# Compressed interaction network over gathered embeddings with a dense top network

A Trainium2 kernel in raw Bass, and a series of changes to it. Each change is traced through the code, then its result is given.

The kernel scores 1024 rows in eight batch tiles of 128; each tile walks its 16 embedding dimensions in four chunks of 40 steps. GpSimd gathers the embeddings and adds partial products, the tensor engine transposes and multiplies, the scalar engine empties PSUM and rounds high parts into F32R, and the vector engine makes pair products, low remainders and multiply-adds. The sync engine moves `x0` and `x2` through DRAM scratch. Layer 0 of the next chunk and the tail of the previous batch tile are interleaved with layer 1, after a prologue that prepares the first chunks. Counting semaphores order every hand-over between engines.

## The inputs

The reference program's inputs, by name, type and shape:

~~~text
dense_ctx: float32 [1024, 16]
ids: int32 [1024, 39]
tbl_0: float32 [125000, 16]
tbl_1: float32 [12500, 16]
tbl_2: float32 [125000, 16]
tbl_3: float32 [125000, 16]
tbl_4: float32 [1250, 16]
tbl_5: float32 [1000, 16]
tbl_6: float32 [1250, 16]
tbl_7: float32 [125000, 16]
tbl_8: float32 [1000, 16]
tbl_9: float32 [1250, 16]
tbl_10: float32 [1000, 16]
tbl_11: float32 [125000, 16]
tbl_12: float32 [125000, 16]
tbl_13: float32 [1000, 16]
tbl_14: float32 [125000, 16]
tbl_15: float32 [125000, 16]
tbl_16: float32 [1250, 16]
tbl_17: float32 [125000, 16]
tbl_18: float32 [1000, 16]
tbl_19: float32 [12500, 16]
tbl_20: float32 [125000, 16]
tbl_21: float32 [125000, 16]
tbl_22: float32 [12500, 16]
tbl_23: float32 [125000, 16]
tbl_24: float32 [1250, 16]
tbl_25: float32 [12500, 16]
tbl_26: float32 [1000, 16]
tbl_27: float32 [1000, 16]
tbl_28: float32 [12500, 16]
tbl_29: float32 [1000, 16]
tbl_30: float32 [1250, 16]
tbl_31: float32 [12500, 16]
tbl_32: float32 [1250, 16]
tbl_33: float32 [1000, 16]
tbl_34: float32 [1000, 16]
tbl_35: float32 [12500, 16]
tbl_36: float32 [1000, 16]
tbl_37: float32 [125000, 16]
tbl_38: float32 [1250, 16]
W_top1: float32 [400, 512]
b_top1: float32 [512]
W_top2: float32 [512, 256]
b_top2: float32 [256]
W_top3: float32 [256, 1]
L0_rec_W0: float32 [128, 1521]
L0_rec_b0: float32 [128]
L0_rec_W1: float32 [128, 4992]
L0_rec_b1: float32 [128]
L0_rec_W2: float32 [128, 4992]
L0_rec_b2: float32 [128]
~~~

## The kernel

This version passes the check below.

~~~python
import concourse.bass as bass
from concourse import mybir
from contextlib import ExitStack
F32 = mybir.dt.float32
F32R = mybir.dt.float32r
I32 = mybir.dt.int32
ALU = mybir.AluOpType
ACT = mybir.ActivationFunctionType
AX = mybir.AxisListType
P = 128
B = 1024
F = 39
D = 16
H = 128
BT = B // P
DC = 4
CH = D // DC
SHIFTS = (F + 1) // 2
SPT = 3
T0 = -(-SHIFTS // SPT)
FX = F + SHIFTS - 1
JB = 4
NB = -(-F // JB)
BANK_ORDER = (0, 1, 2, 9, 3, 4, 5, 6, 7, 8)
ACT_STEPS = (1, 4, 6, 9)
DVE_STEPS = tuple(s for s in range(NB) if s not in ACT_STEPS)
NA, ND1 = len(ACT_STEPS), len(DVE_STEPS)
PROD_SLOTS = NA
P_SLOTS = 2
B_SLOTS = 4
X2_SLOTS = 2
NG = P // 8
JX = F + 1
GU = NG + 5
TOP1, TOP2, ND = 512, 256, 16
SLOTS = DC * NB
EVERY = 5
S_PAIR, S_HI, S_LO, S_MM = -4, -3, -2, 2
S_X1, S_XL = 34, 35
S_X0, S_X0_OUT = 28, (29, 35, 37)
S_FIELDS = 20
G_AT = {((20 + 4 * g) // SLOTS, (20 + 4 * g) % SLOTS): g for g in range(NG)}
DENSE_AT = (2, 4)
W2_AT = {(2, 11 + 2 * n): n for n in range(13)}
TOP1_AT, TOP2_AT, TOP3_AT = (3, 3), (3, 13), (3, 18)
DIAG_AT = {(2, 2 + 7 * r): r for r in range(4)}
DIAG_PARTS = (1, 3)
GATHERS = 3
EARLY = 5
EARLY_FIELDS = GATHERS * EARLY
def fields(k):
    return min(JB, F - JB * k)
MACS_TO = [sum(fields(BANK_ORDER[s]) for s in DVE_STEPS[:n + 1]) for n in range(ND1)]
MACS = MACS_TO[-1]
def due(c, s, start):
    for ahead in (1, 2):
        t, off = divmod(s - (ahead - 1) * SLOTS - start, EVERY)
        if off == 0 and 0 <= t < T0:
            return c + ahead, t
    return None
def transposed_bank_order():
    order = {}
    for c in range(CH):
        steps = [((S_PAIR + EVERY * t) % SLOTS, "pair", t) for t in range(T0)] + [(S_X0, "x0", 0)]
        steps += [(s, "diag", r) for (cc, s), r in DIAG_AT.items() if cc == c]
        for _, kind, n in sorted(steps):
            order[c, kind, n] = len(order)
    return order
TR_ORDER = transposed_bank_order()
TR_PER_ITER = len(TR_ORDER)
def cin_tower(nc, dense_ctx, ids, tables, W_top1, b_top1, W_top2, b_top2, W_top3,
              W0, b0, W1, b1, W2, b2, out):
    x0_dram = nc.dram_tensor("x0_scratch", (FX, DC * P), F32, kind="Internal").ap()
    x2_dram = nc.dram_tensor("x2_scratch", (P * D, H), F32, kind="Internal").ap()
    ctx = ExitStack()
    with ctx:
        def sb(name, shape, dt=F32):
            return ctx.enter_context(nc.sbuf_tensor(name, shape, dt))
        def pb(name):
            return ctx.enter_context(nc.psum_tensor(name, [P, 512], F32))
        def sem(name):
            return ctx.enter_context(nc.semaphore(name))
        ident = sb("ident", [P, P])
        mask = sb("mask", [P, 8])
        ids_sb = sb("ids_sb", [P, F], I32)
        e_land = sb("e_land", [P, F, D])
        e_tr = sb("e_tr", [P, D, F])
        e_sc = sb("e_sc", [P, D, F])
        x0c = sb("x0c", [F, DC * P])
        x0a = sb("x0a", [SPT * F, DC * P])
        x0s = sb("x0s", [P, B_SLOTS, DC * P])
        x0bd = sb("x0bd", [F, P, D])
        pairs_hi = sb("pairs_hi", [SPT * F, P_SLOTS, 512], F32R)
        pairs_lo = sb("pairs_lo", [SPT * F, P_SLOTS, 512], F32R)
        w0s = x0s[:, :, :].rearrange("p n c -> p (n c)")[:, 0:SHIFTS * F]
        w0hi = sb("w0hi", [SPT * F, T0, H], F32R)
        w0lo = sb("w0lo", [SPT * F, T0, H], F32R)
        x1f = sb("x1f", [P, 512])
        x1hi = sb("x1hi", [P, CH, 512], F32R)
        x1lo = sb("x1lo", [P, CH, 512], F32R)
        z0part = sb("z0part", [P, CH, P])
        w1hi = sb("w1hi", [P, F * H], F32R)
        w1lo = sb("w1lo", [P, F * H], F32R)
        w2T = sb("w2T", [P, F, H])
        prods = sb("prods", [P, PROD_SLOTS, JB * H])
        acc = sb("acc", [P, 2, 2, H])
        psum4 = sb("psum4", [P, JB * H])
        psum2 = sb("psum2", [P, 2 * H])
        total = sb("total", [P, 2 * H])
        x2t = sb("x2t", [P, X2_SLOTS, H])
        x2g = sb("x2g", [P, NG, H])
        diag = sb("diag", [P, NG, 8, JX])
        gram = sb("gram", [P, JX, P])
        w1raw = gram[:, :, :].rearrange("p j b -> p (j b)")
        w2raw = diag[:, :, :, :].rearrange("p g b j -> p (g b j)")
        W0N = (FX + 1) * F
        w0x = w2raw[:, 0:W0N]
        w0y = w2raw[:, W0N:2 * W0N]
        b0c = sb("b0c", [P, 1])
        b1rep = sb("b1rep", [P, H])
        b2c = sb("b2c", [P, 1])
        b2sum = sb("b2sum", [P, 1])
        bt1 = sb("bt1", [P, TOP1 // P])
        bt2 = sb("bt2", [P, TOP2 // P])
        wt1 = sb("wt1", [P, 3, TOP1])
        wt1d = sb("wt1d", [ND, TOP1])
        wt2 = sb("wt2", [P, TOP1 // P, TOP2])
        wt3 = sb("wt3", [P, TOP2 // P])
        z0T = sb("z0T", [P, P])
        z2T = sb("z2T", [P, P])
        dn = sb("dn", [P, ND])
        dnT = sb("dnT", [ND, P])
        h1T = sb("h1T", [P, TOP1 // P, P])
        h2T = sb("h2T", [P, TOP2 // P, P])
        y_sb = sb("y_sb", [1, P])
        yd = [pb("yd0"), pb("yd1")]
        ya = [pb("ya0"), pb("ya1")]
        tr = [pb("tr0"), pb("tr1")]
        l0 = pb("l0")
        tail = pb("tail")
        consts_done = sem("consts_done")
        w0_loaded = sem("w0_loaded")
        w1_loaded = sem("w1_loaded")
        w2_loaded = sem("w2_loaded")
        small_loaded = sem("small_loaded")
        w0_summed = sem("w0_summed")
        wtr = sem("wtr")
        w_hi = sem("w_hi")
        w_lo = sem("w_lo")
        setup_done = sem("setup_done")
        ids_loaded = sem("ids_loaded")
        gathered = sem("gathered")
        e_copied = sem("e_copied")
        x0_tr = sem("x0_tr")
        x0_out = sem("x0_out")
        x0_stored = sem("x0_stored")
        a_loaded = sem("a_loaded")
        b_loaded = [sem(f"b_loaded{n}") for n in range(B_SLOTS)]
        pairs_made = sem("pairs_made")
        diag_tr = sem("diag_tr")
        pairs_rounded = sem("pairs_rounded")
        pairs_split = sem("pairs_split")
        diag_made = sem("diag_made")
        l0_mm = sem("l0_mm")
        x1_out = sem("x1_out")
        x1_split = sem("x1_split")
        z0_done = sem("z0_done")
        yd_ready = sem("yd_ready")
        ya_ready = sem("ya_ready")
        macs = sem("macs")
        prods_ready = sem("prods_ready")
        prods_added = sem("prods_added")
        folded = sem("folded")
        x2_ready = sem("x2_ready")
        x2_stored = [sem(f"x2_stored{n}") for n in range(X2_SLOTS)]
        x2_loaded = [sem("x2_loaded0"), sem("x2_loaded1")]
        dense_loaded = sem("dense_loaded")
        tail_ready = sem("tail_ready")
        tail_done = sem("tail_done")
        y_free = sem("y_free")
        idle_banks = (tail, tr[0], tr[1], l0)
        block = ctx.enter_context(nc.Block())
        def wait(eng, s, value):
            if not isinstance(value, int) or value > 0:
                eng.wait_ge(s, value)
        def iterations(eng, body, ends=1):
            body(0)
            with eng.Fori(1, BT - ends) as i:
                body(i)
            for i in range(BT - ends, BT):
                body(i)
        def first(i):
            return isinstance(i, int) and i == 0
        def last(i):
            return isinstance(i, int) and i == BT - 1
        def more(i, n):
            return not isinstance(i, int) or i + n < BT
        def tr_bank(c, kind, n):
            return tr[(T0 + 3 + TR_ORDER[c, kind, n]) % 2]
        def due_here(i, c, s, start):
            tile = due(c, s, start)
            return None if tile is None or (last(i) and tile[0] >= CH) else tile
        def pair_step(c, t):
            return c - 1 if S_PAIR + EVERY * t >= 0 else c - 2
        def wait_tr_free(eng, i, c, kind, n):
            before = TR_ORDER[c, kind, n] - 2
            ago = 1 if before < 0 else 0
            cc, kk, nn = next(key for key, use in TR_ORDER.items() if use == before + ago * TR_PER_ITER)
            cc -= ago * CH
            if kk == "pair":
                of = cc + 1 if S_PAIR + EVERY * nn >= 0 else cc + 2
                wait(eng, pairs_split, i * (CH * T0) + (of * T0 + nn + 1))
            elif kk == "x0":
                wait(eng, x0_out, i * (3 * CH) + ((cc + 2) * 3 + 2))
            else:
                wait(eng, diag_made, i * 4 + nn + 1)
        def rows(t):
            return (min(SHIFTS, SPT * (t + 1)) - SPT * t) * F
        @block.sync
        def _(sp):
            def ahead_of_wait(*values):
                for v in values:
                    if not isinstance(v, int):
                        sp.lower_val(v)
                return values
            def load_ids(b):
                row, reads = ahead_of_wait(b * P, b * (16 * F))
                wait(sp, gathered, reads)
                sp.dma_start(ids_sb[:, :], ids[bass.ds(row, P), :]).then_inc(ids_loaded, 16)
            load_ids(0)
            w0v = W0.rearrange("h (a k) -> h a k", k=F)
            w0xv = w0x[:, 0:FX * F].rearrange("p (a k) -> p a k", k=FX)
            sp.dma_start(w0xv[:, :, 0:F], w0v).then_inc(w0_loaded, 16)
            sp.dma_start(w0xv[:, :, F:FX], w0v[:, :, 0:FX - F]).then_inc(w0_loaded, 16)
            sp.dma_start(w0y[:, 0:F * F], W0).then_inc(w0_loaded, 16)
            sp.dma_start(w0y[:, F * F:FX * F], W0[:, 0:(FX - F) * F]).then_inc(w0_loaded, 16)
            sp.dma_start(w1raw[:, 0:F * H], W1).then_inc(w1_loaded, 16)
            with nc.allow_non_contiguous_dma(reason="biases and the last layer's weights, once"):
                sp.dma_start(b0c[:, :], b0.rearrange("(p o) -> p o", o=1)).then_inc(small_loaded, 16)
                sp.dma_start(b1rep[:, :], b1.rearrange("(o h) -> o h", o=1).to_broadcast([P, H])).then_inc(small_loaded, 16)
                sp.dma_start(b2c[:, :], b2.rearrange("(p o) -> p o", o=1)).then_inc(small_loaded, 16)
                sp.dma_start(bt1[:, :], b_top1.rearrange("(m p) -> p m", p=P)).then_inc(small_loaded, 16)
                sp.dma_start(bt2[:, :], b_top2.rearrange("(m p) -> p m", p=P)).then_inc(small_loaded, 16)
                sp.dma_start(wt3[:, :], W_top3.rearrange("(m p) o -> p (m o)", p=P)).then_inc(small_loaded, 16)
            sp.dma_start(wt1[:, :, :], W_top1[0:3 * H, :].rearrange("(k p) n -> p k n", p=P)).then_inc(small_loaded, 16)
            sp.dma_start(wt1d[:, :], W_top1[3 * H:3 * H + ND, :]).then_inc(small_loaded, 16)
            sp.dma_start(wt2[:, :, :], W_top2.rearrange("(k p) n -> p k n", p=P)).then_inc(small_loaded, 16)
            sp.wait_ge(w0_summed, SHIFTS)
            sp.dma_start(w2raw[:, 0:F * H], W2).then_inc(w2_loaded, 16)
            x2_rows = x2_dram.rearrange("(b d) k -> b d k", d=D)
            def load_dense(k):
                sp.dma_start(dn[:, :], dense_ctx[bass.ds(k * P, P), :]).then_inc(dense_loaded, 16)
            def store_y(k):
                sp.dma_start(out[bass.ds(k * P, P), :].rearrange("b o -> o b"), y_sb[:, :]).then_inc(y_free, 16)
            def store_x0(i, c):
                q = i * CH + c
                copied, made = ahead_of_wait(i * (3 * CH) + (c * 3 + 1), i * (CH * T0) + c * T0)
                wait(sp, pairs_made, made)
                wait(sp, x0_out, copied)
                sp.dma_start(x0_dram[0:F, :], x0c[:, :]).then_inc(x0_stored, 16)
                sp.dma_start(x0_dram[F:FX, :], x0c[0:FX - F, :]).then_inc(x0_stored, 16)
            def load_x0a(i, c):
                stores, = ahead_of_wait(i * (32 * CH) + (c + 1) * 32)
                wait(sp, x0_stored, stores)
                sp.dma_start(x0a[:, :], bass.AP(tensor=x0_dram.tensor, offset=x0_dram.offset,
                                                ap=[[0, SPT], [DC * P, F], [1, DC * P]])).then_inc(a_loaded, 16)
            def load_x0s(i, c, t):
                m = c * T0 + t
                made, = ahead_of_wait(i * (CH * T0) + (m - B_SLOTS + 1))
                wait(sp, pairs_made, made)
                slot = m % B_SLOTS
                sp.dma_start(x0s[0:rows(t), slot, :],
                             bass.AP(tensor=x0_dram.tensor, offset=x0_dram.offset + SPT * t * DC * P,
                                     ap=[[DC * P, rows(t) // F], [DC * P, F], [1, DC * P]])).then_inc(b_loaded[slot], 16)
            load_ids(1)
            sp.wait_ge(wtr, 2)
            store_x0(0, 0)
            load_x0a(0, 0)
            for t in range(T0):
                load_x0s(0, 0, t)
            store_x0(0, 1)
            load_x0a(0, 1)
            for t in range(B_SLOTS):
                load_x0s(0, 1, t)
            def body(i):
                if not first(i):
                    load_dense(i - 1)
                for u in range(D):
                    if u == D - EARLY - 1 and more(i, 2):
                        load_ids(i + 2)
                    c, dd = divmod(u, DC)
                    if dd < 2 and not (last(i) and c == CH - 1):
                        for t in ((4, 5), (6,))[dd]:
                            load_x0s(i, c + 1, t)
                    if dd == 2 and not (last(i) and c >= CH - 2):
                        store_x0(i, c + 2)
                        load_x0a(i, c + 2)
                        for t in range(B_SLOTS):
                            load_x0s(i, c + 2, t)
                    loads, tiles = ahead_of_wait(i * 16, i * D + u + 1)
                    if u == 0 and not first(i):
                        wait(sp, x2_loaded[0], loads)
                        wait(sp, x2_loaded[1], loads)
                    wait(sp, x2_ready, tiles)
                    sp.dma_start(x2_rows[:, u, :], x2t[:, u % X2_SLOTS, :]).then_inc(x2_stored[u % X2_SLOTS], 16)
                stores, uses = ahead_of_wait((i + 1) * (16 * D // X2_SLOTS), i * GU)
                for n in range(X2_SLOTS):
                    wait(sp, x2_stored[n], stores)
                if not first(i):
                    wait(sp, tail_done, uses)
                for n in range(2):
                    half = slice(n * NG // 2, (n + 1) * NG // 2)
                    sp.dma_start(x2g[:, half, :], x2_dram.rearrange("(g r) k -> r g k", r=P)[:, half, :])\
                        .then_inc(x2_loaded[n], 16)
                if not first(i):
                    store_y(i - 1)
            iterations(sp, body, ends=2)
            load_dense(BT - 1)
            sp.wait_ge(tail_done, BT * GU)
            store_y(BT - 1)
            sp.wait_ge(y_free, 16 * (BT + 1))
        @block.gpsimd
        def _(pool):
            pool.memset(y_sb[:, :], 0.0).then_inc(y_free, 16)
            pool.memset(ident[:, :], 0.0).then_inc(consts_done, 1)
            pool.memset(mask[:, :], 1.0).then_inc(consts_done, 1)
            pool.wait_ge(consts_done, 2)
            pool.affine_select(out=ident[:, :], in_=ident[:, :], compare_op=ALU.not_equal, fill=1.0,
                               base=0, pattern=[[-1, P]], channel_multiplier=1).then_inc(consts_done, 1)
            pool.affine_select(out=mask[:, :], in_=mask[:, :], compare_op=ALU.is_ge, fill=0.0,
                               base=0, pattern=[[-D, 8]], channel_multiplier=1).then_inc(consts_done, 1)
            pool.wait_ge(consts_done, 4)
            pool.affine_select(out=mask[:, :], in_=mask[:, :], compare_op=ALU.is_ge, fill=0.0,
                               base=D - 1, pattern=[[D, 8]], channel_multiplier=-1).then_inc(consts_done, 1)
            def gather(f):
                pool.indirect_dma_start(out=e_land[:, f, :], out_offset=None, in_=tables[f],
                                        in_offset=bass.IndirectOffsetOnAxis(ap=ids_sb[:, f:f + 1], axis=0),
                                        ).then_inc(gathered, 16)
            pool.wait_ge(ids_loaded, 16)
            for f in range(F):
                gather(f)
            pool.wait_ge(ids_loaded, 32)
            pool.wait_ge(e_copied, 1)
            for f in range(EARLY_FIELDS):
                gather(f)
            def add_banks(i, u):
                for e in range(NA - 1):
                    wait(pool, prods_ready, i * (D * NA) + (u * NA + e + 2))
                    wait(pool, prods_added, i * (D * (NA - 1)) + (u * (NA - 1) + e))
                    left = prods[:, 0, :] if e == 0 else psum4[:, :]
                    pool.tensor_tensor(psum4[:, :], left, prods[:, e + 1, :], ALU.add).then_inc(prods_added, 1)
            def finish_tile(i, u):
                wait(pool, prods_added, i * (D * (NA - 1)) + ((u + 1) * (NA - 1)))
                pool.tensor_tensor(psum2[:, :], psum4[:, 0:2 * H], psum4[:, 2 * H:4 * H], ALU.add).then_inc(folded, 1)
                wait(pool, folded, i * (2 * D) + (2 * u + 1))
                wait(pool, macs, i * (D * MACS) + (u + 1) * MACS)
                pool.tensor_tensor(total[:, :], psum2[:, :], acc[:, u % 2, :, :].rearrange("p m h -> p (m h)"),
                                   ALU.add).then_inc(folded, 1)
                wait(pool, folded, i * (2 * D) + (2 * u + 2))
                wait(pool, x2_stored[u % X2_SLOTS], (i * (D // X2_SLOTS) + u // X2_SLOTS) * 16)
                pool.tensor_tensor(x2t[:, u % X2_SLOTS, :], total[:, 0:H], total[:, H:2 * H], ALU.add).then_inc(x2_ready, 1)
            def body(i):
                for u in range(D):
                    if u == D - EARLY and more(i, 2):
                        wait(pool, ids_loaded, (i + 3) * 16)
                        wait(pool, e_copied, i + 2)
                    add_banks(i, u)
                    if u >= D - EARLY and more(i, 2):
                        for n in range(GATHERS):
                            gather((u - D + EARLY) * GATHERS + n)
                    if more(i, 1):
                        for f in range(EARLY_FIELDS + u * GATHERS, min(EARLY_FIELDS + (u + 1) * GATHERS, F)):
                            gather(f)
                    finish_tile(i, u)
            iterations(pool, body, ends=2)
        @block.tensor
        def _(pe):
            pe.wait_ge(consts_done, 3)
            banks = yd + ya
            n = 0
            def transpose_weights(raw, cols, count):
                nonlocal n
                for g in range(0, count, 4):
                    if n >= 4:
                        if n - 4 < 2 + NB:
                            pe.wait_ge(w_lo, n - 3)
                        else:
                            pe.wait_ge(w_hi, n - 3)
                    for t in range(g, min(g + 4, count)):
                        m = cols(t)
                        ins = pe.transpose(banks[n % 4][0:m.stop - m.start, (t - g) * P:(t - g + 1) * P],
                                           raw[:, m], ident[:, :])
                    ins.then_inc(wtr, 1)
                    n += 1
            pe.wait_ge(w0_summed, SHIFTS)
            transpose_weights(w0s, lambda t: slice(SPT * F * t, SPT * F * t + rows(t)), T0)
            pe.wait_ge(w1_loaded, 16)
            transpose_weights(w1raw, lambda t: slice(H * t, H * t + H), F)
            pe.wait_ge(w2_loaded, 16)
            transpose_weights(w2raw, lambda t: slice(H * t, H * t + H), F)
            def x0_transpose_waits(i, c):
                wait_tr_free(pe, i, c - 2, "x0", 0)
                wait(pe, e_copied, i + (1 + c // CH))
            def diag_transpose_waits(i, r):
                wait(pe, x0_out, i * (3 * CH) + (3 * CH - 1))
                wait_tr_free(pe, i, 2, "diag", r)
            def x0_transpose(c, bank):
                for d in range(DC):
                    ins = pe.transpose(bank[0:F, d * P:(d + 1) * P], e_tr[:, (c % CH) * DC + d, :], ident[:, :])
                ins.then_inc(x0_tr, 1)
            def layer0(i, c, t):
                q = i * CH + c
                if t == 0:
                    wait(pe, x1_out, q * 2)
                    wait(pe, x1_split, q * 2 - 1)
                wait(pe, pairs_split, q * T0 + (t + 1))
                slot = (c * T0 + t) % P_SLOTS
                hi, lo = pairs_hi[0:rows(t), slot, :], pairs_lo[0:rows(t), slot, :]
                whi, wlo = w0hi[0:rows(t), t, :], w0lo[0:rows(t), t, :]
                pe.matmul(l0[:, :], lhsT=whi, rhs=hi, start=(t == 0), stop=False)
                pe.matmul(l0[:, :], lhsT=wlo, rhs=hi, start=False, stop=False)
                pe.matmul(l0[:, :], lhsT=whi, rhs=lo, start=False, stop=(t == T0 - 1)).then_inc(l0_mm, 1)
            def diag_transpose(i, r):
                bank = tr_bank(2, "diag", r)
                for g in range(4):
                    rows_bd = x0bd[:, (4 * r + g) * 8:(4 * r + g + 1) * 8, :].rearrange("p b d -> p (b d)")
                    ins = pe.transpose(bank[:, g * F:(g + 1) * F], rows_bd, ident[0:F, 0:F])
                ins.then_inc(diag_tr, 1)
            def layer1_bank(i, c, s):
                dd, step = divmod(s, NB)
                k, u = BANK_ORDER[step], c * DC + dd
                if s == 0:
                    wait(pe, x1_split, (i * CH + c) * 2 + 1)
                cols = slice(k * JB * H, (k * JB + fields(k)) * H)
                n = fields(k) * H
                if step in DVE_STEPS:
                    g = u * ND1 + DVE_STEPS.index(step)
                    uu, e = divmod(g - 2, ND1)
                    wait(pe, macs, i * (D * MACS) + (uu * MACS + MACS_TO[e]))
                    bank, ready = yd[g % 2], yd_ready
                else:
                    g = u * NA + ACT_STEPS.index(step)
                    wait(pe, prods_ready, i * (D * NA) + (g - 1))
                    bank, ready = ya[g % 2], ya_ready
                hi = x1hi[:, c, dd * P:(dd + 1) * P]
                lo = x1lo[:, c, dd * P:(dd + 1) * P]
                pe.matmul(bank[:, 0:n], lhsT=hi, rhs=w1hi[:, cols], start=True, stop=False)
                pe.matmul(bank[:, 0:n], lhsT=hi, rhs=w1lo[:, cols], start=False, stop=False)
                pe.matmul(bank[:, 0:n], lhsT=lo, rhs=w1hi[:, cols], start=False, stop=True).then_inc(ready, 1)
            def group(k, g, banks=(tail,)):
                if g % (NG // 2) == 0:
                    wait(pe, x2_loaded[2 * g // NG], (k + 1) * 16)
                if g == 0:
                    wait(pe, diag_made, (k + 1) * 4)
                    wait(pe, setup_done, 1)
                if g >= len(banks):
                    wait(pe, tail_done, k * GU + (g - len(banks) + 1))
                pe.matmul(banks[g % len(banks)][:, 0:8 * JX], lhsT=x2g[:, g, :],
                          rhs=diag[:, g, :, :].rearrange("p b j -> p (b j)"),
                          start=True, stop=True).then_inc(tail_ready, 1)
            def dense_transpose(k):
                wait(pe, dense_loaded, (k + 1) * 16)
                wait(pe, tail_done, k * GU + NG)
                pe.transpose(tail[0:ND, 0:P], dn[:, :], ident[:, :]).then_inc(tail_ready, 1)
            def layer2(k, n):
                if n == 0:
                    wait(pe, tail_done, k * GU + NG + 1)
                for j in range(3 * n, 3 * n + 3):
                    ins = pe.matmul(tail[:, 0:P], lhsT=w2T[:, j, :], rhs=gram[:, j, :],
                                    start=(j == 0), stop=(j == F - 1))
                if n == F // 3 - 1:
                    ins.then_inc(tail_ready, 1)
            def top1(k):
                wait(pe, z0_done, k + 1)
                wait(pe, tail_done, k * GU + NG + 2)
                for m in range(TOP1 // P):
                    cols = slice(m * P, (m + 1) * P)
                    pe.matmul(tail[:, cols], lhsT=wt1[:, 0, cols], rhs=z0T[:, :], start=True, stop=False)
                    pe.matmul(tail[:, cols], lhsT=wt1[:, 1, cols], rhs=gram[:, F, :], start=False, stop=False)
                    pe.matmul(tail[:, cols], lhsT=wt1[:, 2, cols], rhs=z2T[:, :], start=False, stop=False)
                    ins = pe.matmul(tail[:, cols], lhsT=wt1d[:, cols], rhs=dnT[:, :], start=False, stop=True)
                ins.then_inc(tail_ready, 1)
            def top2(k):
                wait(pe, tail_done, k * GU + NG + 3)
                for m in range(TOP2 // P):
                    cols = slice(m * P, (m + 1) * P)
                    for t in range(TOP1 // P):
                        ins = pe.matmul(tail[:, cols], lhsT=wt2[:, t, cols], rhs=h1T[:, t, :],
                                        start=(t == 0), stop=(t == TOP1 // P - 1))
                ins.then_inc(tail_ready, 1)
            def top3(k):
                wait(pe, tail_done, k * GU + NG + 4)
                for t in range(TOP2 // P):
                    ins = pe.matmul(tail[0:1, 0:P], lhsT=wt3[:, t:t + 1], rhs=h2T[:, t, :],
                                    start=(t == 0), stop=(t == TOP2 // P - 1))
                ins.then_inc(tail_ready, 1)
            def tail_steps(k, c, s, banks=(tail,)):
                if (c, s) in G_AT:
                    group(k, G_AT[c, s], banks)
                if (c, s) == DENSE_AT:
                    dense_transpose(k)
                if (c, s) in W2_AT:
                    layer2(k, W2_AT[c, s])
                if (c, s) == TOP1_AT:
                    top1(k)
                if (c, s) == TOP2_AT:
                    top2(k)
                if (c, s) == TOP3_AT:
                    top3(k)
            pe.wait_ge(w_lo, 2)
            pe.wait_ge(e_copied, 1)
            x0_transpose(0, tr[0])
            for t in range(T0):
                layer0(0, 0, t)
            pe.wait_ge(pairs_split, T0 - 1)
            x0_transpose(1, tr[0])
            pe.wait_ge(w_hi, n)
            pe.wait_ge(w_lo, 2 + NB)
            pe.wait_ge(small_loaded, 16 * 9)
            def body(i):
                for c in range(CH):
                    ahead = not (last(i) and c == CH - 1)
                    for s in range(SLOTS):
                        if s == S_X0 and not (last(i) and c >= CH - 2):
                            x0_transpose_waits(i, c + 2)
                        if due_here(i, c, s, S_MM):
                            layer0(i, *due(c, s, S_MM))
                        if (c, s) in DIAG_AT:
                            diag_transpose_waits(i, DIAG_AT[c, s])
                        if not first(i):
                            tail_steps(i - 1, c, s)
                        layer1_bank(i, c, s)
                        if s == S_X0 and not (last(i) and c >= CH - 2):
                            x0_transpose(c + 2, tr_bank(c, "x0", 0))
                        if (c, s) in DIAG_AT:
                            diag_transpose(i, DIAG_AT[c, s])
            iterations(pe, body)
            for c in range(CH):
                for s in range(SLOTS):
                    tail_steps(BT - 1, c, s, idle_banks)
        @block.scalar
        def _(act):
            banks = yd + ya
            act.wait_ge(wtr, 1)
            act.activation(w0hi[:, 0:4, :], banks[0][0:SPT * F, :].rearrange("p (t h) -> p t h", h=H),
                           ACT.Copy).then_inc(w_hi, 1)
            act.wait_ge(wtr, 2)
            short = T0 - 1
            act.activation(w0hi[:, 4:short, :], banks[1][0:SPT * F, 0:(short - 4) * P].rearrange("p (t h) -> p t h", h=H),
                           ACT.Copy)
            act.activation(w0hi[0:rows(short), short, :], banks[1][0:rows(short), (short - 4) * P:(T0 - 4) * P],
                           ACT.Copy).then_inc(w_hi, 1)
            def copy_fields(b):
                act.wait_ge(gathered, (b + 1) * (16 * F))
                act.activation(e_tr[:, :, :], e_land[:, :, :].rearrange("p f d -> p d f"), ACT.Copy).then_inc(e_copied, 1)
            def weights():
                n = 2
                for g in range(NB):
                    m = fields(g) * H
                    act.wait_ge(wtr, n + 1)
                    act.activation(w1hi[:, g * JB * H:g * JB * H + m], banks[n % 4][:, 0:m], ACT.Copy).then_inc(w_hi, 1)
                    n += 1
                for g in range(NB):
                    act.wait_ge(wtr, n + 1)
                    act.activation(w2T[:, g * JB:g * JB + fields(g), :],
                                   banks[n % 4][:, 0:fields(g) * H].rearrange("p (t h) -> p t h", h=H), ACT.Copy)\
                        .then_inc(w_hi, 1)
                    n += 1
                act.wait_ge(small_loaded, 16 * 9)
                act.activation(b2sum[:, :], b2c[:, :], ACT.Copy, scale=float(D)).then_inc(w_hi, 1)
            def x0_copies(i, c, part, bank):
                cc = c % CH
                if part == 0:
                    wait(act, x0_tr, i * CH + (c + 1))
                    wait(act, x0_stored, i * (32 * CH) + c * 32)
                    act.activation(x0c[:, :], bank[0:F, :], ACT.Copy).then_inc(x0_out, 1)
                elif part == 1:
                    if c == CH:
                        wait(act, diag_tr, (i + 1) * 4)
                    act.activation(x0bd[:, :, cc * DC:(cc + 1) * DC].rearrange("p b d -> p d b"),
                                   bank[0:F, :].rearrange("p (d b) -> p d b", b=P), ACT.Copy).then_inc(x0_out, 1)
                else:
                    wait(act, macs, (i * CH + c - CH + 1) * (DC * MACS) if not first(i) or c >= CH else 0)
                    act.activation(e_sc[:, cc * DC:(cc + 1) * DC, :], e_tr[:, cc * DC:(cc + 1) * DC, :],
                                   ACT.Copy).then_inc(x0_out, 1)
            def pair_copy(i, c, t, bank):
                wait(act, pairs_made, (i * CH + c) * T0 + (t + 1))
                wait(act, l0_mm, (i * CH + c) * T0 + (t - P_SLOTS + 1))
                act.activation(pairs_hi[0:rows(t), (c * T0 + t) % P_SLOTS, :], bank[0:rows(t), :], ACT.Copy)\
                    .then_inc(pairs_rounded, 1)
            def diag_blocks(i, r, part):
                if part == 0:
                    wait(act, diag_tr, i * 4 + (r + 1))
                    if r == 0 and first(i):
                        wait(act, setup_done, 1)
                    elif r == 0:
                        wait(act, tail_ready, (i - 1) * GU + NG)
                x0 = tr_bank(2, "diag", r)[:, 0:4 * F].rearrange("p (g j) -> p g j", j=F)
                for b in range(4 * part, 4 * part + 4):
                    ins = act.activation(diag[:, 4 * r:4 * r + 4, b, 0:F], x0, ACT.Copy, scale=mask[:, b:b + 1])
                if part == 1:
                    ins.then_inc(diag_made, 1)
            def x1_copies(i, c):
                q = i * CH + c
                wait(act, l0_mm, (q + 1) * T0)
                wait(act, x1_split, q * 2)
                act.activation(x1f[:, :], l0[:, :], ACT.Identity, bias=b0c[:, :]).then_inc(x1_out, 1)
                wait(act, ya_ready, (q - CH + 1) * (DC * NA))
                act.activation(x1hi[:, c % CH, :], l0[:, :], ACT.Identity, bias=b0c[:, :]).then_inc(x1_out, 1)
            def layer1_bank(i, c, s):
                dd, step = divmod(s, NB)
                k, u, e = BANK_ORDER[step], c * DC + dd, ACT_STEPS.index(step)
                g = u * NA + e
                if dd == 0 and e == 0:
                    wait(act, x0_out, (i * CH + c + 1) * 3)
                wait(act, ya_ready, i * (D * NA) + (g + 1))
                wait(act, prods_added, i * (D * (NA - 1)) + ((u - 1) * (NA - 1) + max(e, 1)))
                for j in range(fields(k)):
                    ins = act.activation(prods[:, e, j * H:(j + 1) * H], ya[g % 2][:, j * H:(j + 1) * H],
                                         ACT.Copy, scale=e_sc[:, u, k * JB + j:k * JB + j + 1])
                ins.then_inc(prods_ready, 1)
            def tail_steps(k, c, s, banks=(tail,)):
                if (c, s - 1) in G_AT:
                    g = G_AT[c, s - 1]
                    wait(act, tail_ready, k * GU + g + 1)
                    act.activation(gram[:, :, 8 * g:8 * g + 8],
                                   banks[g % len(banks)][:, 0:8 * JX].rearrange("p (b j) -> p j b", j=JX), ACT.Copy).then_inc(tail_done, 1)
                if (c, s - 1) == DENSE_AT:
                    wait(act, tail_ready, k * GU + NG + 1)
                    act.activation(dnT[:, :], tail[0:ND, 0:P], ACT.Copy).then_inc(tail_done, 1)
                if (c, s - 2) == max(W2_AT):
                    wait(act, tail_ready, k * GU + NG + 2)
                    act.activation(z2T[:, :], tail[:, 0:P], ACT.Identity, bias=b2sum[:, :]).then_inc(tail_done, 1)
                if (c, s - 2) == TOP1_AT:
                    wait(act, tail_ready, k * GU + NG + 3)
                    for m in range(TOP1 // P):
                        ins = act.activation(h1T[:, m, :], tail[:, m * P:(m + 1) * P], ACT.Relu, bias=bt1[:, m:m + 1])
                    ins.then_inc(tail_done, 1)
                if (c, s - 1) == TOP2_AT:
                    wait(act, tail_ready, k * GU + NG + 4)
                    for m in range(TOP2 // P):
                        ins = act.activation(h2T[:, m, :], tail[:, m * P:(m + 1) * P], ACT.Relu, bias=bt2[:, m:m + 1])
                    ins.then_inc(tail_done, 1)
                if (c, s - 1) == TOP3_AT:
                    wait(act, tail_ready, k * GU + NG + 5)
                    wait(act, y_free, (k + 1) * 16)
                    act.activation(y_sb[:, :], tail[0:1, 0:P], ACT.Copy).then_inc(tail_done, 1)
            weights()
            copy_fields(0)
            for part in range(3):
                x0_copies(0, 0, part, tr[0])
            for t in range(T0):
                pair_copy(0, 0, t, tr[(1 + t) % 2])
            x0_copies(0, 1, 0, tr[0])
            x1_copies(0, 0)
            for part in (1, 2):
                x0_copies(0, 1, part, tr[0])
            pair_copy(0, 1, 0, tr[1])
            def body(i):
                for c in range(CH):
                    ahead = not (last(i) and c == CH - 1)
                    for s in range(SLOTS):
                        if s in S_X0_OUT and not (last(i) and c >= CH - 2):
                            x0_copies(i, c + 2, S_X0_OUT.index(s), tr_bank(c, "x0", 0))
                        if ahead and s == S_X1:
                            x1_copies(i, c + 1)
                        if due_here(i, c, s, S_HI):
                            cc, t = due(c, s, S_HI)
                            pair_copy(i, cc, t, tr_bank(pair_step(cc, t), "pair", t))
                        for part, after in enumerate(DIAG_PARTS):
                            if (c, s - after) in DIAG_AT:
                                diag_blocks(i, DIAG_AT[c, s - after], part)
                        if c == 2 and s == S_FIELDS and not last(i):
                            wait(act, x0_tr, (i + 1) * CH)
                            wait(act, x0_out, (i + 1) * (CH * 3))
                            copy_fields(i + 1)
                        if not first(i):
                            tail_steps(i - 1, c, s)
                        if s % NB in ACT_STEPS:
                            layer1_bank(i, c, s)
            iterations(act, body)
            for c in range(CH):
                for s in range(SLOTS):
                    tail_steps(BT - 1, c, s, idle_banks)
        @block.vector
        def _(dve):
            def pair_products(i, c, t, bank):
                if t == 0:
                    wait(dve, a_loaded, i * (16 * CH) + (c + 1) * 16)
                m = c * T0 + t
                wait(dve, b_loaded[m % B_SLOTS], i * (CH * T0 // B_SLOTS * 16) + (m // B_SLOTS + 1) * 16)
                if pair_step(c, t) >= 0:
                    wait_tr_free(dve, i, pair_step(c, t), "pair", t)
                else:
                    wait(dve, x0_out, 2 if (c, t) == (0, 1) else 0)
                    wait(dve, pairs_split, t - 1 if c == 0 else T0)
                dve.tensor_tensor(bank[0:rows(t), :], x0a[0:rows(t), :], x0s[0:rows(t), m % B_SLOTS, :], ALU.mult)\
                    .then_inc(pairs_made, 1)
            dve.wait_ge(w0_loaded, 16 * 4)
            diagonal = w0x[:, :].rearrange("p (a r) -> p r a", r=FX + 1)
            for s in range(SHIFTS):
                dst = w0s[:, s * F:(s + 1) * F]
                if s == 0:
                    dve.tensor_copy(dst, diagonal[:, 0, :]).then_inc(w0_summed, 1)
                else:
                    other = w0y[:, s * F:s * F + (F + 1) * F].rearrange("p (a r) -> p r a", r=F + 1)[:, 0, :]
                    dve.tensor_tensor(dst, diagonal[:, s, :], other, ALU.add).then_inc(w0_summed, 1)
            banks = yd + ya
            for n, (t, count) in enumerate(((0, 4), (4, T0 - 5), (T0 - 1, 1))):
                bank, at = (banks[0], 0) if n == 0 else (banks[1], t - 4)
                dve.wait_ge(w_hi, min(n, 1) + 1)
                r = rows(t)
                ins = dve.tensor_tensor(w0lo[0:r, t:t + count, :],
                                        bank[0:r, at * P:(at + count) * P].rearrange("p (t h) -> p t h", h=H),
                                        w0hi[0:r, t:t + count, :].bitcast(F32), ALU.subtract)
                if n != 1:
                    ins.then_inc(w_lo, 1)
            for g in range(NB):
                dve.wait_ge(w_hi, 2 + g + 1)
                cols = slice(g * JB * H, (g * JB + fields(g)) * H)
                dve.tensor_tensor(w1lo[:, cols], banks[(2 + g) % 4][:, 0:fields(g) * H],
                                  w1hi[:, cols].bitcast(F32), ALU.subtract).then_inc(w_lo, 1)
            dve.wait_ge(consts_done, 5)
            dve.wait_ge(wtr, 2 + 2 * NB)
            dve.tensor_copy(diag[:, :, :, F], mask[:, :].rearrange("p (o b) -> p o b", o=1).to_broadcast([P, NG, 8]))\
                .then_inc(setup_done, 1)
            def pair_remainder(i, c, t, bank):
                wait(dve, pairs_rounded, (i * CH + c) * T0 + (t + 1))
                r, slot = rows(t), (c * T0 + t) % P_SLOTS
                dve.tensor_tensor(pairs_lo[0:r, slot, :], bank[0:r, :], pairs_hi[0:r, slot, :].bitcast(F32),
                                  ALU.subtract).then_inc(pairs_split, 1)
            def x1_remainder(i, c):
                q = i * CH + c
                wait(dve, x1_out, (q + 1) * 2)
                dve.scalar_tensor_tensor(x1lo[:, c % CH, :], l0[:, :], b0c[:, :], x1hi[:, c % CH, :].bitcast(F32),
                                         ALU.add, ALU.subtract).then_inc(x1_split, 1)
                wait(dve, z0_done, i + (c // CH))
                dve.tensor_reduce(z0part[:, c % CH, :], x1f[:, :].rearrange("p (d b) -> p b d", b=P),
                                  AX.X, ALU.add).then_inc(x1_split, 1)
            def z0_total(i):
                if not first(i):
                    wait(dve, tail_ready, (i - 1) * GU + NG + 3)
                wait(dve, x1_split, (i + 1) * (2 * CH))
                dve.tensor_reduce(z0T[:, :], z0part[:, :, :].rearrange("p c b -> p b c"), AX.X, ALU.add)\
                    .then_inc(z0_done, 1)
            def layer1_bank(i, c, s):
                dd, step = divmod(s, NB)
                k, u, e = BANK_ORDER[step], c * DC + dd, DVE_STEPS.index(step)
                g = u * ND1 + e
                if s == 0:
                    wait(dve, x0_out, (i * CH + c + 1) * 3)
                wait(dve, yd_ready, i * (D * ND1) + (g + 1))
                if e == 0:
                    wait(dve, folded, i * (2 * D) + 2 * (u - 1))
                for j in range(fields(k)):
                    m = MACS_TO[e] - fields(k) + j
                    a = acc[:, u % 2, m % 2, :]
                    y = yd[g % 2][:, j * H:(j + 1) * H]
                    x = e_sc[:, u, k * JB + j:k * JB + j + 1]
                    if m == 0:
                        ins = dve.scalar_tensor_tensor(a, y, x, b1rep[:, :], ALU.mult, ALU.add)
                    elif m == 1:
                        ins = dve.tensor_scalar(a, y, x, None, ALU.mult)
                    else:
                        wait(dve, macs, i * (D * MACS) + (u * MACS + m - 1))
                        ins = dve.scalar_tensor_tensor(a, y, x, a, ALU.mult, ALU.add)
                    ins.then_inc(macs, 1)
            for t in range(T0):
                pair_products(0, 0, t, tr[(1 + t) % 2])
                if t >= 1:
                    pair_remainder(0, 0, t - 1, tr[t % 2])
            pair_remainder(0, 0, T0 - 1, tr[T0 % 2])
            x1_remainder(0, 0)
            pair_products(0, 1, 0, tr[1])
            pair_remainder(0, 1, 0, tr[1])
            def body(i):
                for c in range(CH):
                    ahead = not (last(i) and c == CH - 1)
                    for s in range(SLOTS):
                        if due_here(i, c, s, S_PAIR):
                            cc, t = due(c, s, S_PAIR)
                            pair_products(i, cc, t, tr_bank(c, "pair", t))
                        if due_here(i, c, s, S_LO):
                            cc, t = due(c, s, S_LO)
                            pair_remainder(i, cc, t, tr_bank(pair_step(cc, t), "pair", t))
                        if (c, s) == (3, 14):
                            z0_total(i)
                        if ahead and s == S_XL:
                            x1_remainder(i, c + 1)
                        if s % NB in DVE_STEPS:
                            layer1_bank(i, c, s)
            iterations(dve, body)
def kernel(**inputs):
    import numpy as _np
    import concourse.bacc as _bacc
    from concourse import mybir as _mybir
    from concourse.bass_utils import run_bass_kernel_spmd as _run
    nc = _bacc.Bacc("TRN2", target_bir_lowering=False, num_devices=1)
    arrays, aps = {}, {}
    for name, value in inputs.items():
        a = _np.ascontiguousarray(value)
        arrays[f"in_{name}"] = a
        aps[name] = nc.dram_tensor(f"in_{name}", a.shape, _mybir.dt.from_np(a.dtype), kind="ExternalInput").ap()
    out = nc.dram_tensor("out_y", (B, 1), F32, kind="ExternalOutput").ap()
    cin_tower(nc, aps["dense_ctx"], aps["ids"], [aps[f"tbl_{f}"] for f in range(F)],
              aps["W_top1"], aps["b_top1"], aps["W_top2"], aps["b_top2"], aps["W_top3"],
              aps["L0_rec_W0"], aps["L0_rec_b0"], aps["L0_rec_W1"], aps["L0_rec_b1"],
              aps["L0_rec_W2"], aps["L0_rec_b2"], out)
    r = _run(nc, [arrays], core_ids=[0])
    return r.results[0]["out_y"]
~~~

## The check

Each version is built for the chip and then run in the instruction-level simulator with its race detector on. The run must end, and the outputs must be finite and agree with the reference within bounds. A version can fail by a data race (a PSUM bank conflict among them), a semaphore race, a deadlock, NaN or inf, wrong values, a read of memory that it has not written, or a refusal by the build. The simulator fills memory that was never written with NaN and refuses most reads of bytes that still belong to an earlier tile.

## Change 1, to the kernel above

~~~diff
--- before.py
+++ after.py
@@ -732,8 +732,8 @@
             def x1_remainder(i, c):
                 q = i * CH + c
                 wait(dve, x1_out, (q + 1) * 2)
-                dve.scalar_tensor_tensor(x1lo[:, c % CH, :], l0[:, :], b0c[:, :], x1hi[:, c % CH, :].bitcast(F32),
-                                         ALU.add, ALU.subtract).then_inc(x1_split, 1)
+                dve.tensor_tensor(x1lo[:, c % CH, :], x1f[:, :], x1hi[:, c % CH, :].bitcast(F32),
+                                  ALU.subtract).then_inc(x1_split, 1)
                 wait(dve, z0_done, i + (c // CH))
                 dve.tensor_reduce(z0part[:, c % CH, :], x1f[:, :].rearrange("p (d b) -> p b d", b=P),
                                   AX.X, ALU.add).then_inc(x1_split, 1)
~~~

In `x1_remainder` the low part `x1lo` is now `x1f` minus `x1hi`, where it was `l0` plus `b0c` minus `x1hi`. Two things are to be checked: whether `x1f` holds this chunk's biased sum, guarded by `x1_out` and `x1_split`, throughout the subtraction, and whether `x1hi` plus `x1lo` still restores the fp32 value of `l0` plus `b0c`.

`x1_copies` writes `x1f`, then `x1hi`, each raising `x1_out` by one. `x1_remainder` waits for `(q + 1) * 2`, so both tiles are complete. The next chunk's `x1_copies` waits for `x1_split` at 2(q + 1), which needs both of chunk q's increments: the new subtraction and the `tensor_reduce`. Hence `x1f` is not rewritten while either reads it, and chunk q + 1 cannot inflate the `x1_out` count.

Both activations apply `ACT.Identity` with `bias=b0c[:, :]` to the same `l0`, which `layer0` does not restart until `x1_out` reaches `q * 2` for its own chunk. The Trainium skill, "ScalarE: Activation LUTs", states that this affine step is one fp32 fused multiply-add with a single rounding. So `x1f` is the fp32 value of `l0` plus `b0c`, and `x1hi` is that value stored as F32R. Their difference is what the F32R store dropped, the same remainder as before.

Both vector inputs are 128-partition SBUF tiles starting in one quadrant. `l0` merely loses a reader, and the subtraction still raises `x1_split`, so the remaining wait on it in `layer0` is still satisfied.

Verdict: it passes the check.

Result: the version passed the check.

## Change 2, to the kernel above

~~~diff
--- before.py
+++ after.py
@@ -21,8 +21,8 @@
 FX = F + SHIFTS - 1
 JB = 4
 NB = -(-F // JB)
-BANK_ORDER = (0, 1, 2, 9, 3, 4, 5, 6, 7, 8)
-ACT_STEPS = (1, 4, 6, 9)
+BANK_ORDER = (0, 9, 1, 2, 3, 4, 5, 6, 7, 8)
+ACT_STEPS = (2, 4, 7, 9)
 DVE_STEPS = tuple(s for s in range(NB) if s not in ACT_STEPS)
 NA, ND1 = len(ACT_STEPS), len(DVE_STEPS)
 PROD_SLOTS = NA
@@ -39,10 +39,14 @@
 S_X1, S_XL = 34, 35
 S_X0, S_X0_OUT = 28, (29, 35, 37)
 S_FIELDS = 20
-G_AT = {((20 + 4 * g) // SLOTS, (20 + 4 * g) % SLOTS): g for g in range(NG)}
-DENSE_AT = (2, 4)
-W2_AT = {(2, 11 + 2 * n): n for n in range(13)}
-TOP1_AT, TOP2_AT, TOP3_AT = (3, 3), (3, 13), (3, 18)
+G_AT = {divmod(19 + 5 * g, SLOTS): g for g in range(NG)}
+DENSE_AT = (2, 16)
+W2_PART = 5
+W2_AT = {divmod(2 * SLOTS + 19 + 5 * n, SLOTS): n for n in range(-(-F // W2_PART))}
+TOP1_AT = {(3, 19): 0, (3, 21): 1, (3, 24): 2, (3, 26): 3}
+TOP2_AT = {(3, 31): 0, (3, 34): 1}
+TOP3_AT = (3, 37)
+S_Z0 = (3, 34)
 DIAG_AT = {(2, 2 + 7 * r): r for r in range(4)}
 DIAG_PARTS = (1, 3)
 GATHERS = 3
@@ -465,29 +469,31 @@
             def layer2(k, n):
                 if n == 0:
                     wait(pe, tail_done, k * GU + NG + 1)
-                for j in range(3 * n, 3 * n + 3):
+                for j in range(W2_PART * n, min(W2_PART * (n + 1), F)):
                     ins = pe.matmul(tail[:, 0:P], lhsT=w2T[:, j, :], rhs=gram[:, j, :],
                                     start=(j == 0), stop=(j == F - 1))
-                if n == F // 3 - 1:
+                if n == len(W2_AT) - 1:
                     ins.then_inc(tail_ready, 1)
-            def top1(k):
-                wait(pe, z0_done, k + 1)
-                wait(pe, tail_done, k * GU + NG + 2)
-                for m in range(TOP1 // P):
-                    cols = slice(m * P, (m + 1) * P)
-                    pe.matmul(tail[:, cols], lhsT=wt1[:, 0, cols], rhs=z0T[:, :], start=True, stop=False)
-                    pe.matmul(tail[:, cols], lhsT=wt1[:, 1, cols], rhs=gram[:, F, :], start=False, stop=False)
-                    pe.matmul(tail[:, cols], lhsT=wt1[:, 2, cols], rhs=z2T[:, :], start=False, stop=False)
-                    ins = pe.matmul(tail[:, cols], lhsT=wt1d[:, cols], rhs=dnT[:, :], start=False, stop=True)
-                ins.then_inc(tail_ready, 1)
-            def top2(k):
-                wait(pe, tail_done, k * GU + NG + 3)
-                for m in range(TOP2 // P):
-                    cols = slice(m * P, (m + 1) * P)
-                    for t in range(TOP1 // P):
-                        ins = pe.matmul(tail[:, cols], lhsT=wt2[:, t, cols], rhs=h1T[:, t, :],
-                                        start=(t == 0), stop=(t == TOP1 // P - 1))
-                ins.then_inc(tail_ready, 1)
+            def top1(k, m):
+                if m == 0:
+                    wait(pe, z0_done, k + 1)
+                    wait(pe, tail_done, k * GU + NG + 2)
+                cols = slice(m * P, (m + 1) * P)
+                pe.matmul(tail[:, cols], lhsT=wt1[:, 0, cols], rhs=z0T[:, :], start=True, stop=False)
+                pe.matmul(tail[:, cols], lhsT=wt1[:, 1, cols], rhs=gram[:, F, :], start=False, stop=False)
+                pe.matmul(tail[:, cols], lhsT=wt1[:, 2, cols], rhs=z2T[:, :], start=False, stop=False)
+                ins = pe.matmul(tail[:, cols], lhsT=wt1d[:, cols], rhs=dnT[:, :], start=False, stop=True)
+                if m == TOP1 // P - 1:
+                    ins.then_inc(tail_ready, 1)
+            def top2(k, m):
+                if m == 0:
+                    wait(pe, tail_done, k * GU + NG + 3)
+                cols = slice(m * P, (m + 1) * P)
+                for t in range(TOP1 // P):
+                    ins = pe.matmul(tail[:, cols], lhsT=wt2[:, t, cols], rhs=h1T[:, t, :],
+                                    start=(t == 0), stop=(t == TOP1 // P - 1))
+                if m == TOP2 // P - 1:
+                    ins.then_inc(tail_ready, 1)
             def top3(k):
                 wait(pe, tail_done, k * GU + NG + 4)
                 for t in range(TOP2 // P):
@@ -501,10 +507,10 @@
                     dense_transpose(k)
                 if (c, s) in W2_AT:
                     layer2(k, W2_AT[c, s])
-                if (c, s) == TOP1_AT:
-                    top1(k)
-                if (c, s) == TOP2_AT:
-                    top2(k)
+                if (c, s) in TOP1_AT:
+                    top1(k, TOP1_AT[c, s])
+                if (c, s) in TOP2_AT:
+                    top2(k, TOP2_AT[c, s])
                 if (c, s) == TOP3_AT:
                     top3(k)
             pe.wait_ge(w_lo, 2)
@@ -593,8 +599,8 @@
                     wait(act, diag_tr, i * 4 + (r + 1))
                     if r == 0 and first(i):
                         wait(act, setup_done, 1)
-                    elif r == 0:
-                        wait(act, tail_ready, (i - 1) * GU + NG)
+                    if not first(i):
+                        wait(act, tail_ready, (i - 1) * GU + 4 * (r + 1))
                 x0 = tr_bank(2, "diag", r)[:, 0:4 * F].rearrange("p (g j) -> p g j", j=F)
                 for b in range(4 * part, 4 * part + 4):
                     ins = act.activation(diag[:, 4 * r:4 * r + 4, b, 0:F], x0, ACT.Copy, scale=mask[:, b:b + 1])
@@ -631,12 +637,12 @@
                 if (c, s - 2) == max(W2_AT):
                     wait(act, tail_ready, k * GU + NG + 2)
                     act.activation(z2T[:, :], tail[:, 0:P], ACT.Identity, bias=b2sum[:, :]).then_inc(tail_done, 1)
-                if (c, s - 2) == TOP1_AT:
+                if (c, s - 2) == max(TOP1_AT):
                     wait(act, tail_ready, k * GU + NG + 3)
                     for m in range(TOP1 // P):
                         ins = act.activation(h1T[:, m, :], tail[:, m * P:(m + 1) * P], ACT.Relu, bias=bt1[:, m:m + 1])
                     ins.then_inc(tail_done, 1)
-                if (c, s - 1) == TOP2_AT:
+                if (c, s - 1) == max(TOP2_AT):
                     wait(act, tail_ready, k * GU + NG + 4)
                     for m in range(TOP2 // P):
                         ins = act.activation(h2T[:, m, :], tail[:, m * P:(m + 1) * P], ACT.Relu, bias=bt2[:, m:m + 1])
@@ -783,7 +789,7 @@
                         if due_here(i, c, s, S_LO):
                             cc, t = due(c, s, S_LO)
                             pair_remainder(i, cc, t, tr_bank(pair_step(cc, t), "pair", t))
-                        if (c, s) == (3, 14):
+                        if (c, s) == S_Z0:
                             z0_total(i)
                         if ahead and s == S_XL:
                             x1_remainder(i, c + 1)
~~~

The change reorders the layer-1 banks, spreads the tail's matmuls over a longer span of steps, moves `z0_total` to `S_Z0` and makes the `diag` wait per quarter. Two things are to be checked: whether `tail_ready` at `(i - 1) * GU + 4 * (r + 1)` covers every read of the `diag` groups that `diag_blocks` overwrites, and whether `z0_total` rewrites `z0T` only after the previous `top1` has read it.

`diag_blocks(i, r, part)` overwrites groups 4r to 4r + 3. `group(i - 1, g)` reads group g and raises `tail_ready` to (i - 1) * 21 + g + 1, so a count of 4(r + 1) covers all four reads. This place holds.

`z0_total` waits for `tail_ready` at NG + 3 = 19 of the previous tile: 16 groups, dense, layer 2, `top1`. That increment sits on the last matmul of m = 3, and the Trainium skill, "TensorE: Matmul & The Clock Gate", states that matmuls complete in program order. This holds too.

`G_AT` is now `divmod(19 + 5 * g, SLOTS)`, which puts g = 4 at (0, 39). The scalar engine empties a group when `(c, s - 1) in G_AT`; that needs s = 40, and s stops at 39. Before group 5, only groups 0 to 3 raise `tail_done`, to 4. In iteration 1 at (1, 4), `group(0, 5)` waits for 5, ahead of that step's `layer1_bank`. The scalar engine at (1, 4) waits for that bank's `ya_ready`, 64 + 17 + 1 = 82, and stands at 81. Its next emptying, at s = 5, needs group 5 itself. The circle closes.

Verdict: it deadlocks.

Result: the version deadlocked.

~~~text
DeadlockException: Deadlock detected!
simulate(): machine quiescent with 9 timeline(s) still parked — deadlock:
  Core 0: PE waits for ACT, ACT waits for PE.
  The program has branches, so an instruction said to be still to come may never run.
  Core 0: PE is stuck at I-3959 (Matmult, kernel.py:462): tail_done (Sem143) is 4 and must be >= 5. ACT I-6722 (Activation, kernel.py:632) adds 1 on each pass of its loop, and ACT is stuck in that loop at I-6880; 56 more instructions would add to it.
  Core 0: ACT is stuck at I-6880 (EventSemaphore, just before kernel.py:625): ya_ready (Sem131) is 81 and must be >= 82. PE I-3618 (Matmult, kernel.py:453) adds 1 on each pass of its loop, and PE is stuck in that loop at I-3959; 127 more instructions would add to it.
[cut]
~~~

## Change 3, to the kernel above

~~~diff
--- before.py
+++ after.py
@@ -771,18 +771,16 @@
                     pair_remainder(0, 0, t - 1, tr[t % 2])
             pair_remainder(0, 0, T0 - 1, tr[T0 % 2])
             x1_remainder(0, 0)
-            pair_products(0, 1, 0, tr[1])
-            pair_remainder(0, 1, 0, tr[1])
             def body(i):
                 for c in range(CH):
                     ahead = not (last(i) and c == CH - 1)
                     for s in range(SLOTS):
-                        if due_here(i, c, s, S_PAIR):
-                            cc, t = due(c, s, S_PAIR)
-                            pair_products(i, cc, t, tr_bank(c, "pair", t))
-                        if due_here(i, c, s, S_LO):
-                            cc, t = due(c, s, S_LO)
-                            pair_remainder(i, cc, t, tr_bank(pair_step(cc, t), "pair", t))
+                        t, off = divmod(s - S_PAIR, EVERY)
+                        if ahead and off == 0 and 0 <= t < T0:
+                            pair_products(i, c + 1, t, tr_bank(c, "pair", t))
+                        t, off = divmod(s - S_PAIR - 2, EVERY)
+                        if ahead and off == 0 and 0 <= t < T0:
+                            pair_remainder(i, c + 1, t, tr_bank(c, "pair", t))
                         if (c, s) == (3, 14):
                             z0_total(i)
                         if ahead and s == S_XL:
~~~

The vector engine loses its prologue calls for tile 0 of chunk 1, and its loop now schedules pairs for chunk `c + 1` alone, straight from `S_PAIR`. Two things are to be checked: whether the loop's steps reach `t` = 0 for every chunk after the first, and whether `pairs_made` and `pairs_rounded` still count the same tiles as the scalar engine's unchanged `pair_copy` calls.

`divmod(s - S_PAIR, EVERY)` is `divmod(s + 4, 5)`: the offset is 0 at s = 1, 6, ..., 26, giving t = 1 to 6, while t = 0 would need s = -4. The remainder's `divmod(s + 2, 5)` likewise begins with t = 1 at s = 3. Tile 0 is never made for any chunk after the first.

The vector prologue leaves `pairs_made` and `pairs_split` at 7. The scalar prologue's `pair_copy(0, 1, 0, tr[1])` waits for `pairs_made` >= 8, and `pair_products(0, 1, 1, ...)` at s = 1 supplies it while writing `tr[0]`. The counts have slipped by one tile: the copy rounds what `tr[1]` kept from tiles 6 and 4 of chunk 0. That wrong value is a second fault, never consumed.

At s = 2 the tensor engine meets `layer0(0, 1, 0)` before `layer1_bank`, and waits for `pairs_split` >= 8. The eighth increment is the remainder at s = 3. The vector engine is still at s = 2, where `layer1_bank` waits for `yd_ready` >= 2, raised by the tensor engine's bank behind that `layer0`. Each waits for the other, and the scalar engine stops at `pairs_made` >= 9.

Verdict: it deadlocks.

Result: the version deadlocked.

~~~text
DeadlockException: Deadlock detected!
simulate(): machine quiescent with 41 timeline(s) still parked — deadlock:
  core 0 I-104: parked on SemWait { wait: SyncWait { sync_type: semaphore, id: 121, ant_name: Some("pairs_made"), wait_mode: sem_ge_imm, wait_value: Some(9), wait_reg: None }, receive_overhead_ns: 0 }
  core 0 I-2773: parked on DeviceAcquire { device: Engine { engine: PE, component: WAIT_STAGE }, role: OTHER, parts: DeviceParts { mask: 65535, mode: 0 } }
  core 0 I-2773: parked on SemWait { wait: SyncWait { sync_type: semaphore, id: 124, ant_name: Some("pairs_split"), wait_mode: sem_ge_imm, wait_value: Some(8), wait_reg: None }, receive_overhead_ns: 29 }
  core 0 I-2774: parked on DeviceAcquire { device: Engine { engine: PE, component: WAIT_STAGE }, role: OTHER, parts: DeviceParts { mask: 65535, mode: 0 } }
[cut]
~~~

## Change 4, on top of change 1

~~~diff
--- before.py
+++ after.py
@@ -34,9 +34,8 @@
 GU = NG + 5
 TOP1, TOP2, ND = 512, 256, 16
 SLOTS = DC * NB
-EVERY = 5
-S_PAIR, S_HI, S_LO, S_MM = -4, -3, -2, 2
-S_X1, S_XL = 34, 35
+S_PAIR, S_MM, EVERY = 0, 6, 4
+S_X1, S_XL = 32, 34
 S_X0, S_X0_OUT = 28, (29, 35, 37)
 S_FIELDS = 20
 G_AT = {((20 + 4 * g) // SLOTS, (20 + 4 * g) % SLOTS): g for g in range(NG)}
@@ -412,7 +411,6 @@
                 q = i * CH + c
                 if t == 0:
                     wait(pe, x1_out, q * 2)
-                    wait(pe, x1_split, q * 2 - 1)
                 wait(pe, pairs_split, q * T0 + (t + 1))
                 slot = (c * T0 + t) % P_SLOTS
                 hi, lo = pairs_hi[0:rows(t), slot, :], pairs_lo[0:rows(t), slot, :]
@@ -501,10 +499,10 @@
                     dense_transpose(k)
                 if (c, s) in W2_AT:
                     layer2(k, W2_AT[c, s])
-                if (c, s) == TOP1_AT:
-                    top1(k)
-                if (c, s) == TOP2_AT:
-                    top2(k)
+                if (c, s) in TOP1_AT:
+                    top1(k, TOP1_AT[c, s])
+                if (c, s) in TOP2_AT:
+                    top2(k, TOP2_AT[c, s])
                 if (c, s) == TOP3_AT:
                     top3(k)
             pe.wait_ge(w_lo, 2)
@@ -655,7 +653,6 @@
             x1_copies(0, 0)
             for part in (1, 2):
                 x0_copies(0, 1, part, tr[0])
-            pair_copy(0, 1, 0, tr[1])
             def body(i):
                 for c in range(CH):
                     ahead = not (last(i) and c == CH - 1)
@@ -664,9 +661,9 @@
                             x0_copies(i, c + 2, S_X0_OUT.index(s), tr_bank(c, "x0", 0))
                         if ahead and s == S_X1:
                             x1_copies(i, c + 1)
-                        if due_here(i, c, s, S_HI):
-                            cc, t = due(c, s, S_HI)
-                            pair_copy(i, cc, t, tr_bank(pair_step(cc, t), "pair", t))
+                        t, off = divmod(s - S_PAIR - 1, EVERY)
+                        if ahead and off == 0 and 0 <= t < T0:
+                            pair_copy(i, c + 1, t, tr_bank(c, "pair", t))
                         for part, after in enumerate(DIAG_PARTS):
                             if (c, s - after) in DIAG_AT:
                                 diag_blocks(i, DIAG_AT[c, s - after], part)
@@ -689,11 +686,11 @@
                     wait(dve, a_loaded, i * (16 * CH) + (c + 1) * 16)
                 m = c * T0 + t
                 wait(dve, b_loaded[m % B_SLOTS], i * (CH * T0 // B_SLOTS * 16) + (m // B_SLOTS + 1) * 16)
-                if pair_step(c, t) >= 0:
-                    wait_tr_free(dve, i, pair_step(c, t), "pair", t)
+                if c == 0:
+                    wait(dve, x0_out, 2 if t == 1 else 0)
+                    wait(dve, pairs_split, t - 1)
                 else:
-                    wait(dve, x0_out, 2 if (c, t) == (0, 1) else 0)
-                    wait(dve, pairs_split, t - 1 if c == 0 else T0)
+                    wait_tr_free(dve, i, c - 1, "pair", t)
                 dve.tensor_tensor(bank[0:rows(t), :], x0a[0:rows(t), :], x0s[0:rows(t), m % B_SLOTS, :], ALU.mult)\
                     .then_inc(pairs_made, 1)
             dve.wait_ge(w0_loaded, 16 * 4)
@@ -771,18 +768,16 @@
                     pair_remainder(0, 0, t - 1, tr[t % 2])
             pair_remainder(0, 0, T0 - 1, tr[T0 % 2])
             x1_remainder(0, 0)
-            pair_products(0, 1, 0, tr[1])
-            pair_remainder(0, 1, 0, tr[1])
             def body(i):
                 for c in range(CH):
                     ahead = not (last(i) and c == CH - 1)
                     for s in range(SLOTS):
-                        if due_here(i, c, s, S_PAIR):
-                            cc, t = due(c, s, S_PAIR)
-                            pair_products(i, cc, t, tr_bank(c, "pair", t))
-                        if due_here(i, c, s, S_LO):
-                            cc, t = due(c, s, S_LO)
-                            pair_remainder(i, cc, t, tr_bank(pair_step(cc, t), "pair", t))
+                        t, off = divmod(s - S_PAIR, EVERY)
+                        if ahead and off == 0 and 0 <= t < T0:
+                            pair_products(i, c + 1, t, tr_bank(c, "pair", t))
+                        t, off = divmod(s - S_PAIR - 2, EVERY)
+                        if ahead and off == 0 and 0 <= t < T0:
+                            pair_remainder(i, c + 1, t, tr_bank(c, "pair", t))
                         if (c, s) == (3, 14):
                             z0_total(i)
                         if ahead and s == S_XL:
~~~

The change starts each chunk's pairs at step 0, every four steps, removes the prologue calls for tile 0 of chunk 1 and a `layer0` wait, and dispatches `top1` and `top2` by membership and index. Two things are to be checked: whether `(c, s) in TOP1_AT` and `(c, s) in TOP2_AT` hold at the intended steps, and whether the first `pair_products` in the loop writes a `tr` bank that `x0_copies(0, 1, ...)` has finished reading.

`TOP1_AT` and `TOP2_AT` are the tuples `(3, 3)` and `(3, 13)`. `(c, s) in TOP1_AT` compares a tuple with the integer 3, so it is false at every step and neither `top1` nor `top2` is issued. The scalar engine would then wait for a `tail_ready` of 19 that stops at 18. That fault lies in chunk 3 of iteration 1.

Step 0 of iteration 0 comes first. There `pair_products(0, 1, 0, ...)` uses `tr_bank(0, "pair", 0)`; its `TR_ORDER` is now 0, so the bank is tr[(7 + 3 + 0) % 2] = `tr[0]`. `wait_tr_free` looks up use -2 + 36 = 34, pair 6 of chunk 3, and asks only for `pairs_split` >= 7, the tile in `tr[1]`.

`tr[0]` holds the transpose that `x0_copies(0, 1, ...)` reads. `a_loaded` implies `x0_out` >= 4, part 0, and `x1_remainder(0, 0)` implies `x1_out` >= 2. Part 1, copying `tr[0]` into `x0bd`, follows both and raises `x0_out` to 5, which this `pair_products` does not await. The vector write of partitions 0-116 can meet the scalar read of 0-38, which the Trainium skill, "PSUM — Partial Sum Buffer", calls a collision.

Verdict: it fails with a data race.

Result: the version failed with a data race.

~~~text
PsumBankConflict: PSUM bank conflict (core 0): DVE WRITE(tr0) and the earlier Activation READ(tr0) both use PSUM bank 4, partitions 0-31, and nothing orders them: the earlier instruction is Activation instruction #39 and engine DVE is only synchronized with Activation instructions through #38. Two engines may not access one 2048-byte PSUM bank within the same 32-partition quadrant at the same time, reads included and whether or not their bytes overlap (here partitions 0-38 on Activation and 0-116 on DVE): the bank is one single-ported RAM per partition and the hardware does not arbitrate. On trn2 the NEFF runs to completion and NRT reports TRAINIUM_NC_ERROR_TYPE_PSUM_COLLISION (NRT_EXEC_COMPLETED_WITH_ERR, code 1004), a colliding read can return corrupted data and a colliding Activation or DVE write is mostly dropped; measured for every pairing of a PE write, an Activation read or write and a DVE read or write in one block, clean across quadrants and across banks. Order the two with a semaphore wait, or put them on different banks. (neuron-cc's scheduler fences such pairs, in a pass concourse does not run; Tile serializes the accesses to each PSUM bank.)
[cut]
~~~
